# A change to a kernel

A Trainium2 kernel in raw Bass for eight cores. Each change is traced through the code before it is run; then its result is given, and at the end why.

## The inputs

From the reference program:

~~~python
kernel_name = 'mk_macaron_d1_jaxref_1024_02a5f0'
def setup_inputs(seed: int = 0):
    np.random.seed(seed)
    _w = jnp.asarray
    def _L0_attn_setup():
        import jax, jax.numpy as jnp
        import numpy as np
        D_MODEL = 1024
        N_HEADS = 16
        HEAD_DIM = D_MODEL // N_HEADS
        key = jax.random.key(seed)
        ks = jax.random.split(key, 9)
        B, T = (2, 2048)
        s = 1.0 / np.sqrt(D_MODEL)
        x = jax.random.normal(ks[0], (B, T, D_MODEL), dtype=jnp.float32)
        Wq = jax.random.uniform(ks[1], (D_MODEL, D_MODEL), jnp.float32, -s, s)
        bq = jax.random.uniform(ks[2], (D_MODEL,), jnp.float32, -s, s)
        Wk = jax.random.uniform(ks[3], (D_MODEL, D_MODEL), jnp.float32, -s, s)
        bk = jax.random.uniform(ks[4], (D_MODEL,), jnp.float32, -s, s)
        Wv = jax.random.uniform(ks[5], (D_MODEL, D_MODEL), jnp.float32, -s, s)
        bv = jax.random.uniform(ks[6], (D_MODEL,), jnp.float32, -s, s)
        Wp = jax.random.uniform(ks[7], (D_MODEL, D_MODEL), jnp.float32, -s, s)
        bp = jax.random.uniform(ks[8], (D_MODEL,), jnp.float32, -s, s)
        return {'x': x, 'Wq': Wq, 'bq': bq, 'Wk': Wk, 'bk': bk, 'Wv': Wv, 'bv': bv, 'Wp': Wp, 'bp': bp}
    _L0_attn_in = _L0_attn_setup()
    def _L0_ffn_setup():
        import jax, jax.numpy as jnp
        import numpy as np
        E = 8
        K = 2
        D = 1024
        B, N = (4, 4096)
        DC = 512
        key = jax.random.key(seed)
        ks = jax.random.split(key, 6)
        x = jax.random.normal(ks[0], (B, N, D), jnp.float32)
        cond = jax.random.normal(ks[1], (B, N, DC), jnp.float32)
        mask = jnp.ones((B, N), jnp.float32)
        W_shared = jax.random.normal(ks[2], (D, D), jnp.float32) * 0.02
        W_expert = jax.random.normal(ks[3], (D, D), jnp.float32) * 0.02
        W_gate = jax.random.normal(ks[4], (D, E - 1), jnp.float32) * 0.02
        bias = jnp.zeros((D,), jnp.float32)
        return dict(x=x, cond=cond, mask=mask, W_shared=W_shared, W_expert=W_expert, W_gate=W_gate, bias=bias)
    _L0_ffn_in = _L0_ffn_setup()
    _d = {
        "L0_attn_x": _L0_attn_in["x"],
        "L0_attn_Wq": _L0_attn_in["Wq"],
        "L0_attn_bq": _L0_attn_in["bq"],
        "L0_attn_Wk": _L0_attn_in["Wk"],
        "L0_attn_bk": _L0_attn_in["bk"],
        "L0_attn_Wv": _L0_attn_in["Wv"],
        "L0_attn_bv": _L0_attn_in["bv"],
        "L0_attn_Wp": _L0_attn_in["Wp"],
        "L0_attn_bp": _L0_attn_in["bp"],
        "L0_ffn_cond": _L0_ffn_in["cond"],
        "L0_ffn_mask": _L0_ffn_in["mask"],
        "L0_ffn_W_shared": _L0_ffn_in["W_shared"],
        "L0_ffn_W_expert": _L0_ffn_in["W_expert"],
        "L0_ffn_W_gate": _L0_ffn_in["W_gate"],
        "L0_ffn_bias": _L0_ffn_in["bias"],
    }
    _x0 = _d["L0_attn_x"]
    _d["L0_attn_x"] = jax.random.normal(jax.random.fold_in(jax.random.key(seed), 1), (16, 2048, 1024), dtype=_x0.dtype)
    del _x0
    return _d
~~~

## The kernel

This version passes the check below. Parts that the changes do not touch are left out, as marked.

~~~python
import contextlib
import numpy as np
import concourse.bass as bass
import concourse.mybir as mybir
from concourse.bass_utils import run_bass_kernel_spmd
F32 = mybir.dt.float32
BF16 = mybir.dt.bfloat16
AF = mybir.ActivationFunctionType
ALU = mybir.AluOpType
AX = mybir.AxisListType
D = 1024
SEQ = 2048
NSEQ = 2
NCHUNK = 8
NTILE = 32
DCN = 8
HPN = 8
EPS = 1e-5
SCALE = 0.125
BOUND = -0.55 * SCALE
NXA = 6
NXC = 12
NXN = 4
NQK = 4
NVT = 3
NST = 6
QUADS = [(i // 4, i % 4, hp, j, i * HPN + hp) for i in range(NCHUNK) for hp in range(HPN)
         for j in range(0, 4 * (i % 4) + 4, 2)]
NQUAD = len(QUADS)
NUNIT = NCHUNK * HPN
START = [0] * (NUNIT + 1)
DIAG = [0] * (NQUAD + 1)
for _k, _q in enumerate(QUADS):
    START[_q[4] + 1] = _k + 1
    DIAG[_k + 1] = DIAG[_k] + (_q[3] >= 4 * _q[1])
LAG = 2
RING = 10240
LOC, PRED = [], []
for _u in range(NUNIT):
# ... lines 40 to 47 left out
    PRED.append(_best[0])
def is_end(k):
    return 0 <= k < NQUAD and k + 1 == START[QUADS[k][4] + 1]
def is_diag(k):
    return 0 <= k < NQUAD and DIAG[k + 1] > DIAG[k]
def is_full(k):
    return 0 <= k < NQUAD and QUADS[k][3] < 4 * QUADS[k][1]
FULL = [0] * (NQUAD + 1)
for _k in range(NQUAD):
    FULL[_k + 1] = FULL[_k] + is_full(_k)
def k_off(c, j):
    return max(0, j - 4 * c) * 128
WSLOT = [j % 14 for j in range(32)] + [4, 5, 6, 7, 8, 9, 0, 1] + [7, 8, 9, 8, 9, 9, 14, 15]
WUSE = [sum(WSLOT[i] == WSLOT[j] for i in range(j)) for j in range(48)]
WPREV = [max([-1] + [i for i in range(j) if WSLOT[i] == WSLOT[j]]) for j in range(48)]
ON_POOL = (17, 19, 21, 23)
def ffn_order(l, i):
    out = []
    for t in range(4):
        for h in range(2):
            out.append(("f", l, 4 * i + t, h))
        if t:
            out.append(("sx", l, 4 * i + t - 1))
    out.append(("sx", l, 4 * i + 3))
    return out
def qkv_order(i):
    return ([("q", i, hp) for hp in range(HPN)] + [("k", i, hp) for hp in range(HPN)]
            + [("v", 4 * i + t, h) for t in range(4) for h in range(2)])
# ... lines 76 to 79 left out
    def one_cast():
        if cast:
            j = cast.pop(0)
            o.extend([("wc", j)] + [("wl", k) for k in range(40) if WPREV[k] == j])
    def ws(j):
        o.extend([("ws", j)] + [("wl", k) for k in range(40) if WPREV[k] == 2 * j or WPREV[k] == 2 * j + 1])
# ... lines 86 to 253 left out
HEAVY = ("q", "k", "v", "f", "p")
DIRECT = NUNIT - 2
def loaded_by(i):
    return min(HPN * i + HPN, DIRECT) - 1
def step_cols(k):
    c, j = QUADS[k][1], QUADS[k][3]
    return [512 - k_off(c, j + m) for m in range(2)]
def valued(k):
    if k >= NQUAD:
        return [k - LAG]
    m = k - START[QUADS[k][4]]
    if m < 2:
        return [k - LAG] if k >= LAG else []
    return [] if m % 2 else [k - LAG, k - LAG + 1]
def scalar_work(k):
    w = sum(250 + 1.68 * n for n in step_cols(k)) if k < NQUAD else 0
    return w + 1230 * is_end(k - LAG - 1)
def tensor_work(k):
    n = 0.42 * sum(step_cols(k)) if k < NQUAD else 0
    v = valued(k)
    return 240 + n + 120 * bool(v) + 0.62 * sum(sum(step_cols(q)) for q in v)
MATMUL = 213
NDC = 8
def make_order():
# ... lines 278 to 281 left out
    def loads():
        nonlocal loaded
        while loaded < NUNIT and START[loaded + 1] <= avail and START[PRED[loaded] + 1] <= max(0, k - LAG):
            out.append(("al", loaded))
            loaded += 1
    heavy = [e[0] in HEAVY for e in other]
    first = other.index(("v", 3, 1))
    end = len(other) - 1
# ... lines 290 to 293 left out
    total = sum(heavy[first + 1:end + 1])
    ready = [sum(heavy[first + 1:other.index(("v", 4 * i + 3, 1)) + 1]) + 6 for i in range(NCHUNK)]
    elapsed = need = 0
    ends, stores = [], []
    p = hold = wait = pend = 0
    def step():
        nonlocal k, elapsed, need
        out.append(("qd", k))
        v = k - LAG
        if is_end(v):
            out.append(("oe", QUADS[v][4]))
            ends.append(QUADS[v][4])
        if is_diag(k - 1):
            out.append(("mk", k - 1))
        if is_full(k - 1):
            out.append(("ps", k - 1))
        elapsed = tensor_work(k) + min(max(0, elapsed - need), 500)
        need = 2500
        if k < NQUAD:
            slow = 0
            for i in range(QUADS[k][4] // HPN, NCHUNK):
                until = ready[i + 1] if i + 1 < NCHUNK else total
                todo = range(k, START[HPN * (i + 1)])
                ahead = max(1, until - p) * NDC * MATMUL + sum(tensor_work(q) for q in todo)
                slow = max(slow, ahead / sum(scalar_work(q) for q in todo))
            need = scalar_work(k) * slow
        k += 1
        loads()
    def spread():
        u = ends.pop(0)
        out.append(("bc", u))
        stores.append([u, 2])
    for n, e in enumerate(other):
        if e[0] == "ol":
            while loaded_by(e[1]) not in stored:
                if ends:
                    spread()
                elif stores:
                    u = stores.pop(0)[0]
                    out.append(("os", u))
                    stored.add(u)
# ... lines 335 to 339 left out
        if n > first:
# ... lines 341 to 346 left out
            for m in range(NDC):
                free = NQUAD <= k < NQUAD + LAG or k < avail and (hold < 0 or k < before)
                if ends:
                    if not m and elapsed >= 2400 and (not free or elapsed + 4 * MATMUL >= need):
                        spread()
                        if free:
                            step()
                elif free and elapsed >= need and m not in (1, NDC - 1):
# ... lines 355 to 365 left out
        if e[0] == "v" and e[1] % 4 == 3 and e[2] == 1:
            pend, wait = START[HPN * (e[1] // 4) + HPN], 2 if e[1] > 3 else 5
            hold, before = wait + 4, START[HPN * (e[1] // 4)]
    while ends or stores:
        if ends:
            spread()
        out.append(("os", stores.pop(0)[0]))
    return out
ORDER = make_order()
def by_dma(e):
    return e[0] == "t" and (e[1], e[2] // 4) not in ((0, 0), (0, 1), (1, 0), (2, NCHUNK - 1))
SHARED = {}
EARLY = [0] * 8
_uses = [0] * 8
_banks = (6, 7, 0, 1, 2, 3, 4)
_turn = 0
for _e in ORDER:
    if _e[0] == "pt":
        _e = _e[1]
    if _e == ("qd", 0):
        EARLY = list(_uses)
        _banks = (6, 7)
    elif _e == ("oe", NUNIT - 1):
        _banks = (6, 7, 0, 1, 2, 3, 4, 5)
    if _e[0] in ("bb", "t", "ga", "f", "q", "k", "v", "n", "b2", "bc", "p") and not by_dma(_e) and _e not in SHARED:
        _b = _banks[_turn % len(_banks)]
        _turn += 1
        SHARED[_e] = (_b, _uses[_b])
        _uses[_b] += 1
ATTENDED = {_e for _e in ORDER[ORDER.index(("oe", NUNIT - 1)):] if _e in SHARED}
ON_DVE = {("t", 0, 4), ("t", 0, 5)} | {("t", 1, _n) for _n in range(4)}
ON_ACT = {("a", 0, _n) for _n in range(4, 8)} | {("a", 1, _n) for _n in range(3)}
XNUSE = {}
for _e in ORDER:
    if _e[0] == "a":
        XNUSE[_e] = len(XNUSE)
XNENTRY = {v: k for k, v in XNUSE.items()}
TDMA = {}
for _e in ORDER:
# ... lines 405 to 407 left out
RCOUNT = {}
_n = [0, 0, 0]
for _e in ORDER:
    if _e[0] in ("r", "rt"):
# ... lines 412 to 414 left out
def x_home(n):
    return (n, 0) if n < 8 else ((n - 8) % NXA, (n - 8) // NXA + 1)
def qk_n(i, hp, is_k):
    return 16 * i + 8 * is_k + hp
def build_program():
    nc = bass.Bass("TRN2", target_bir_lowering=False, dynamic_dma_scratch_size=4096)
    x_in = nc.dram_tensor("x", [NSEQ * SEQ, D], F32, kind="ExternalInput").ap()
    out = nc.dram_tensor("out", [NSEQ * SEQ, D], F32, kind="ExternalOutput").ap()
    wts = nc.dram_tensor("wts", [2, 4, 128, D], F32, kind="ExternalInput").ap()
    wte = nc.dram_tensor("wte", [2, 4, 128, D], F32, kind="ExternalInput").ap()
    wtq = nc.dram_tensor("wtq", [D, D], F32, kind="ExternalInput").ap()
    wtk = nc.dram_tensor("wtk", [D, D], F32, kind="ExternalInput").ap()
    wtv = nc.dram_tensor("wtv", [D, D], F32, kind="ExternalInput").ap()
    wtp = nc.dram_tensor("wtp", [D, D], F32, kind="ExternalInput").ap()
    wg = nc.dram_tensor("wg", [128, DCN, 7], F32, kind="ExternalInput").ap()
    b_q = nc.dram_tensor("b_q", [128, DCN], F32, kind="ExternalInput").ap()
    b_k = nc.dram_tensor("b_k", [128, DCN], F32, kind="ExternalInput").ap()
    b_v = nc.dram_tensor("b_v", [1, D], F32, kind="ExternalInput").ap()
    b_p = nc.dram_tensor("b_p", [1, D], F32, kind="ExternalInput").ap()
    b_f = nc.dram_tensor("b_f", [1, D], F32, kind="ExternalInput").ap()
    x1d = nc.dram_tensor("x1d", [NTILE, 128, D], F32, kind="Internal").ap()
    qd = nc.dram_tensor("qd", [NSEQ, HPN, 128, SEQ], BF16, kind="Internal").ap()
    kd = nc.dram_tensor("kd", [NSEQ, HPN, 128, SEQ], BF16, kind="Internal").ap()
    vd = nc.dram_tensor("vd", [NSEQ, HPN, 128, 16, 128], BF16, kind="Internal").ap()
    od = nc.dram_tensor("od", [NCHUNK, HPN, 128, 512], BF16, kind="Internal").ap()
    with contextlib.ExitStack() as st:
        def sb(name, shape, dt):
            return st.enter_context(nc.sbuf_tensor(name, shape, dt))
        def sem(name):
            return st.enter_context(nc.semaphore(name))
        WF = sb("WF", [128, DCN, D], BF16)
        WP = sb("WP", [128, DCN, D], BF16)
        WQKV = sb("WQKV", [128, 3, DCN, D], BF16)
        WGT = sb("WGT", [128, DCN, 7], BF16)
        WGS = sb("WGS", [128, DCN, 7], F32)
        BQ = sb("BQ", [128, DCN], F32)
        BK = sb("BK", [128, DCN], F32)
        BV = sb("BV", [128, D], BF16)
        BP = sb("BP", [128, D], BF16)
        BF = sb("BF", [128, D], BF16)
        TRI = sb("TRI", [128, 128], BF16)
        IDE = sb("IDE", [128, 128], BF16)
        ONES = sb("ONES", [128, 128], BF16)
        SEL = sb("SEL", [128, 2, 128], BF16)
        BD = sb("BD", [128, 2, 32], BF16)
        ATT = sb("ATT", [128, NST * 2 * D], BF16)
        PT = sb("PT", [128, 2, 4, 512], BF16)
        OS = sb("OS", [128, 2, 512], F32)
        DSB = sb("DSB", [128, 2, 512], BF16)
        PSB = sb("PSB", [128, 4, 2, 512], BF16)
        RR = sb("RR", [128, 2, 512], F32)
        OTT = sb("OTT", [128, 2, 512], BF16)
        XC = sb("XC", [128, NXA, D], F32)
        XN = sb("XN", [128, NXN, D], BF16)
        XT1 = sb("XT1", [128, DCN, 512], BF16)
        XT2 = sb("XT2", [128, 2, DCN, 512], BF16)
        QKS = sb("QKS", [128, NQK, 512], BF16)
        SQ = sb("SQ", [128, 8, 512], BF16)
        VST = sb("VST", [128, NVT, D], BF16)
        BNS = sb("BNS", [128, 8, 12], F32)
        MV = sb("MV", [128, 3, 2, 4, 2], F32)
        LV = sb("LV", [128, 3, 4], F32)
        RS = sb("RS", [128, 3, 2, 4], F32)
        NGM = sb("NGM", [128, 4], F32)
        NMR = sb("NMR", [128, 4], F32)
        GM = sb("GM", [128, 4], F32)
        GD = sb("GD", [128, 4, 8], F32)
        GE = sb("GE", [128, 4, 8], F32)
        G8 = sb("G8", [128, 4, 8], F32)
        GT = sb("GT", [128, 4], F32)
        GR = sb("GR", [128, 4], F32)
        GW = sb("GW", [128, 4, 2], F32)
        GG = sb("GG", [128, 2, 4], F32)
        NQN = sb("NQN", [128, 2, NCHUNK], F32)
        NM = sb("NM", [128, 1], F32)
        NV = sb("NV", [128, 1], F32)
        DG = sb("DG", [128, 128], BF16)
        MB = sb("MB", [128, NCHUNK, 4, 2], F32)
        PS = st.enter_context(nc.psum_tensor("PS", [128, 8, 512], F32))
        S_BANK, O_BANK, D_BANK = 0, 4, 5
        XCC = WQKV[:, 1:3, :, :].bitcast(F32).rearrange("p a c f -> p (a c) f").rearrange(
            "p (n m) f -> p n (m f)", n=8)
        XP = PT[:, :, :, :].bitcast(F32).rearrange("p a b f -> p a (b f)")
        STG = ATT[:, :].bitcast(F32).rearrange("p (n f) -> p n f", n=NST)
        STP = WP[:, :, :].bitcast(F32).rearrange("p c f -> p (c f)").rearrange("p (n f) -> p n f", n=4)
        STV = WQKV[:, 2, :, :].bitcast(F32).rearrange("p c f -> p (c f)").rearrange("p (n f) -> p n f", n=4)
        ROWS = [RR[0:1, :, :].rearrange("p c f -> p (c f)"), OS[0:1, :, :].rearrange("p c f -> p (c f)"),
                SQ[0:1, 0:4, :].bitcast(F32).rearrange("p c f -> p (c f)")]
        CASTS = [DSB[0:1, :, :].rearrange("p c f -> p (c f)"), OTT[0:1, :, :].rearrange("p c f -> p (c f)"),
                 VST[0:1, 2, :]]
        BROAD = [BF, BV, BP]
        def piece(j):
            b = WSLOT[j]
            if b < NST:
                return STG[:, b, :]
            if b >= 14:
                return XC[:, b - 14, :]
            return STP[:, b - 6, :] if b < 10 else STV[:, b - 10, :]
        def xt(l, i):
            if l == 0 and i != 1:
                return XT1[:, :, :]
            return XT2[:, i % 2, :, :]
        def xtile(l, n):
            b = x_home(n)[0] if l < 2 else n % NXC
            if b < NXA:
                return XC[:, b, :]
            return XP[:, b - NXA, :] if l < 2 else XCC[:, b - NXA, :]
        def otc(i):
            return XT1[:, :, :] if i % 2 == 0 else WQKV[:, 0, :, 0:512]
        def qtile(u):
            return ATT[:, LOC[u][0]:LOC[u][0] + 512]
        def ktile(u):
            return ATT[:, LOC[u][0] + 512:(LOC[u][0] + LOC[u][1] + 512) // 2]
        def vtile(u):
            return ATT[:, (LOC[u][0] + LOC[u][1] + 512) // 2:LOC[u][1]]
        def ptile(k):
            if k % 3 < 2:
                return PT[:, k % 3, :, :]
            return ATT[:, RING:RING + 2048].rearrange("p (a f) -> p a f", a=4)
        def diagonal(p, off):
            q = p[:, :, off:off + 128].rearrange("p (m h) f -> p m h f", h=2)
            a = [list(d) for d in q.ap]
            a[1][0] += 128
            return bass.AP(tensor=q.tensor, offset=q.offset, ap=a)
        def sbank(e):
            return PS[:, SHARED[e][0], :]
        g_c = sem("g_const")
# ... lines 542 to 544 left out
        v_c = sem("v_const")
# ... lines 546 to 558 left out
        p_qk = sem("p_scores")
        p_pv = sem("p_values")
        p_ds = sem("p_sums")
        v_ch = sem("v_chain")
# ... lines 563 to 566 left out
        v_mk = sem("v_mask")
        v_ps = sem("v_pairsum")
        v_oe = sem("v_oevac")
        v_ds = sem("v_sums")
# ... lines 571 to 581 left out
        g_wc = sem("g_wcast")
        def filled(e, entry):
            b, m = SHARED[entry]
            e.wait_ge(p_sh[b], m + 1)
        def read_out(e, entry):
            b, m = SHARED[entry]
            e.wait_ge(r_sh[b], m + 1)
        def transposed(e, entry):
            if entry in TDMA:
                b, m = TDMA[entry]
                e.wait_ge(d_t[b], 16 * m)
            else:
                read_out(e, entry)
        def was_filled(instr, entry):
            instr.then_inc(p_sh[SHARED[entry][0]], 1)
        def was_read(instr, entry):
            instr.then_inc(r_sh[SHARED[entry][0]], 1)
        def old_tile_free(e, entry):
            l, n = entry[1], entry[2]
            i, t = divmod(n, 4)
            if t == 0 and l == 0 and i > 1:
                filled(e, ("f", 0, n - 1, 1))
            if t == 0 and l == 1 and i == 1:
                filled(e, ("f", 0, 7, 1))
            if t == 0 and l and i >= 2:
                filled(e, ("v", 4 * (i - 2) + 3, 1) if l == 1 else ("f", 1, 4 * (i - 2) + 3, 1))
            if t == 0 and l == 2 and i < 2:
                filled(e, ("v", NTILE - 1, 1))
            return xt(l, i)[:, :, t * 128:(t + 1) * 128]
        def summed(e, j):
            e.wait_ge(v_ws, j + 1 - 2 * (j > 5) - (j - 3) * (3 < j < 6))
            if j > 3:
                e.wait_ge(g_ws, min(2, j - 3))
        def sum_pieces(e, j):
            h, m = divmod(j, 4)
            a, b = 2 * j, 2 * j + 1
            for p in (a, b):
                e.wait_ge(d_wl[WSLOT[p]], 16 * (WUSE[p] + 1))
            return e.tensor_tensor(WF[:, 2 * m:2 * m + 2, h * 512:(h + 1) * 512],
                                   piece(a).rearrange("p (c f) -> p c f", c=2),
                                   piece(b).rearrange("p (c f) -> p c f", c=2), ALU.add)
        def cast(e, j):
            m = sum(p <= j for p in ON_POOL)
            if j - 15 - m:
                e.wait_ge(a_wc, j - 15 - m)
            if m:
                e.wait_ge(g_wc, m)
        def cast_piece(e, j, copy):
            w, dc = divmod(j - 16, 8)
            dst = WP[:, dc, :] if w == 3 else WQKV[:, w, dc, :]
            if j == 32 or j >= 40:
                cast(e, j - 1)
            e.wait_ge(d_wl[WSLOT[j]], 16 * (WUSE[j] + 1))
            return copy(dst, piece(j))
# ... lines 636 to 648 left out
        def store_qk(e, en):
            i, hp = en[1], en[2]
            m = qk_n(i, hp, en[0] == "k")
            dst = qd if en[0] == "q" else kd
            read_out(e, en)
            e.dma_start(out=dst[i // 4, hp, :, (i % 4) * 512:(i % 4 + 1) * 512],
                        in_=QKS[:, m % NQK, :]).then_inc(d_qk[m % NQK], 16)
        def store_v(e, en):
            m = en[1]
            read_out(e, ("v", m, 0))
            read_out(e, en)
            e.dma_start(out=vd[m // 16, :, :, m % 16, :].rearrange("h p f -> p h f"),
                        in_=VST[:, m % NVT, :].rearrange("p (h f) -> p h f", h=HPN)).then_inc(d_v[m % NVT], 16)
        def gpsimd_program(e):
            n = 0
            def const(instr):
                nonlocal n
                instr.then_inc(g_c, 1)
                n += 1
                e.wait_ge(g_c, n)
# ... lines 669 to 672 left out
            const(e.affine_select(out=IDE[:, :], in_=IDE[:, :], compare_op=ALU.not_equal,
                                  fill=1.0, base=0, pattern=[[-1, 128]], channel_multiplier=1))
            const(e.memset(ONES[:, :], 1.0))
            const(e.memset(SEL[:, :, :], 0.0))
            const(e.memset(SEL[0:64, 0, 0:64], 1.0 / 32))
            const(e.memset(SEL[64:128, 0, 64:128], 1.0 / 32))
            const(e.memset(SEL[0:32, 1, 0:64], 1.0 / 32))
            const(e.memset(SEL[64:96, 1, 64:128], 1.0 / 32))
            const(e.memset(BD[:, :, :], 0.0))
            for b in range(2):
                const(e.memset(BD[0:64, b, 2 * b:2 * b + 1], 1.0))
# ... lines 684 to 686 left out
            def add_bias(x, b):
                for f in range(0, D, 256):
                    i = e.tensor_tensor(x[:, f:f + 256], x[:, f:f + 256], b[:, f:f + 256], ALU.add)
                return i
            for en in ORDER:
# ... lines 692 to 719 left out
                elif en[0] == "bc":
# ... lines 721 to 728 left out
                    for h in range(2):
                        f = slice(256 * h, 256 * h + 256)
                        m = e.tensor_tensor(to[:, f], OS[:, u % 2, f], RR[:, u % 2, f], ALU.mult)
                    m.then_inc(g_ot, 1)
        G_CONST = 16
        def sync_program(e):
            for en in ORDER:
# ... lines 736 to 773 left out
                elif en[0] == "al":
# ... lines 775 to 785 left out
                    if PRED[u] >= 0:
                        e.wait_ge(p_pv, START[PRED[u] + 1])
                    w = (c + 1) * 512
                    e.dma_start(out=qtile(u), in_=qd[s, hp, :, c * 512:w]).then_inc(d_al[u % 4], 16)
                    e.dma_start(out=ktile(u), in_=kd[s, hp, :, 0:w]).then_inc(d_al[u % 4], 16)
                    e.dma_start(out=vtile(u).rearrange("p (j f) -> p j f", f=128),
                                in_=vd[s, hp, :, 0:4 * c + 4, :]).then_inc(d_al[u % 4], 16)
                elif en[0] == "t" and en in TDMA:
                    l, n = en[1], en[2]
# ... lines 795 to 798 left out
                elif en[0] == "os" and en[1] < DIRECT:
                    u = en[1]
                    e.wait_ge(g_ot, u + 1)
                    e.dma_start(out=od[u // HPN, u % HPN], in_=OTT[:, u % 2, :]).then_inc(d_os[u % 2], 16)
                elif en[0] == "ol":
                    i = en[1]
# ... lines 805 to 830 left out
        def tensor_program(e):
            e.wait_ge(g_c, G_CONST)
            after = set()
            def bank_free(en):
                b, m = SHARED[en]
                if m:
                    e.wait_ge(r_sh[b], m)
                if en in ATTENDED and b < S_BANK + 4 and b not in after:
                    e.wait_ge(a_ex, 2 * NQUAD)
                elif en in ATTENDED and b in (O_BANK, D_BANK) and b not in after:
                    e.wait_ge(v_oe, NUNIT)
                if en in ATTENDED:
                    after.add(b)
            def scores(k):
                s, c, hp, j, u = QUADS[k]
                q, kk = qtile(u), ktile(u)
                if k == START[u]:
                    e.wait_ge(d_al[u % 4], 48 * (u // 4 + 1))
                for m in range(2):
                    off = k_off(c, j + m)
                    if k:
                        e.wait_ge(a_ex, 2 * (k - 1) + m + 1)
                    else:
                        for h in range(2):
                            e.wait_ge(r_sh[S_BANK + 2 * m + h], EARLY[S_BANK + 2 * m + h])
                    for h in range(2):
                        i = e.matmul(PS[:, S_BANK + 2 * m + h, off:512],
                                     kk[64 * h:64 * h + 64, (j + m) * 128:(j + m + 1) * 128],
                                     q[64 * h:64 * h + 64, off:512],
                                     start=True, stop=True)
                    i.then_inc(p_qk, 1)
            def values(k):
                s, c, hp, j, u = QUADS[k]
                end = 4 * c + 3
                vv = vtile(u)
                e.wait_ge(a_ex, 2 * k + 2)
                if is_diag(k):
                    e.wait_ge(v_mk, DIAG[k + 1])
                if j == 0:
                    if u:
                        e.wait_ge(v_oe, u)
                    else:
                        e.wait_ge(r_sh[O_BANK], EARLY[O_BANK])
                for m in range(2):
                    off = k_off(c, j + m)
                    v = (j + m) * 128
                    for g in range(4):
                        i = e.matmul(PS[32 * g:32 * g + 32, O_BANK, off:512],
                                     vv[:, v + 32 * g:v + 32 * g + 32], ptile(k)[:, 2 * m + g // 2, off:512],
                                     start=(j + m == 0), stop=(j + m == end))
                if is_full(k):
                    i.then_inc(p_pv, 1)
                    return
                for m in range(2):
                    off = k_off(c, j + m)
                    for h in range(2):
                        g = 2 * h + (m if c else 0)
                        i = e.matmul(PS[32 * g:32 * g + 32, D_BANK, off:512], ONES[:, 0:32],
                                     ptile(k)[:, 2 * m + h, off:512],
                                     start=(j == 0 and c == 0 and m == 0),
                                     stop=(j + m >= end - (1 if c else 0)))
                i.then_inc(p_pv, 1)
            def sums(k):
                e.wait_ge(v_ps, FULL[k + 1])
                for h in range(2):
                    for q in (k - 1, k):
                        g = 2 * h + q % 2
                        i = e.matmul(PS[32 * g:32 * g + 32, D_BANK, :], ONES[:, 0:32], PSB[:, FULL[q] % 4, h, :],
                                     start=(QUADS[k - 1][3] == 0), stop=False)
                i.then_inc(p_ds, 1)
            done = {}
            late = []
            def product(en, upto):
                kind = en[0]
                begin = done.get(en, 0)
                done[en] = upto
                if not begin:
                    bank_free(en)
                if kind in ("q", "k"):
                    i, hp = en[1], en[2]
                    w = int(kind == "k")
                    if not begin and hp == 0:
                        for t in range(4):
                            transposed(e, ("t", 1, 4 * i + t))
                        if i == 0:
                            cast(e, 31 if w else 23)
                else:
                    n, h = en[-2], en[-1]
                    i, t = divmod(n, 4)
                if kind == "v" and n == 0 and h == 0 and not begin:
                    cast(e, 39)
                if kind == "p" and not begin:
                    if t == 0 and h == 0:
                        e.wait_ge(d_ol[i % 2], 16 * (i // 2 + 1))
                    if n == 0 and h == 0:
                        cast(e, 47)
                for dc in range(begin, upto):
                    if kind == "f":
                        if en[1] == 0 and n == 0 and dc % 2 == 0:
                            summed(e, 4 * h + dc // 2)
                        a = xt(2 * en[1], i)[:, dc, t * 128:(t + 1) * 128]
                        b = WF[:, dc, h * 512:(h + 1) * 512]
                    elif kind == "v":
                        a = XT2[:, i % 2, dc, t * 128:(t + 1) * 128]
                        b = WQKV[:, 2, dc, h * 512:(h + 1) * 512]
                    elif kind == "p":
                        if n == NTILE - 4 and h == 0 and dc >= DIRECT % HPN:
                            e.wait_ge(g_ot, NUNIT + dc - HPN + 1)
                        a = otc(i)[:, dc, t * 128:(t + 1) * 128]
                        b = WP[:, dc, h * 512:(h + 1) * 512]
                    else:
                        a = WQKV[:, w, dc, hp * 128:(hp + 1) * 128]
                        b = XT2[:, i % 2, dc, :]
                    m = e.matmul(sbank(en), a, b, start=(dc == 0), stop=(dc == DCN - 1))
                if upto == DCN:
                    was_filled(m, en)
            for en in ORDER:
                kind = en[0]
                if kind == "qd":
# ... lines 950 to 952 left out
                    if late and valued(k):
                        sums(late.pop())
                    for v in valued(k):
                        values(v)
                    if is_full(valued(k)[-1] if valued(k) else -1):
                        late.append(valued(k)[-1])
# ... lines 959 to 978 left out
                elif kind == "ga":
                    l, i = en[1], en[2]
                    x = xt(2 * l, i)
                    bank_free(en)
                    if l == 0 and i == 0:
                        e.wait_ge(v_c, 2)
# ... lines 985 to 1000 left out
                elif kind == "b2":
                    s = en[1]
                    bank_free(en)
                    e.wait_ge(v_dg, s + 1)
                    was_filled(e.matmul(sbank(en)[:, 0:128], ONES[:, :], DG[:, :], start=True, stop=True), en)
                elif kind == "bc":
                    u = en[1]
                    bank_free(en)
                    e.wait_ge(v_ds, u + 1)
                    was_filled(e.matmul(sbank(en), SEL[:, 0 if u // HPN % 4 else 1, :], DSB[:, u % 2, :],
                                        start=True, stop=True), en)
        def vector_program(e):
            nch = 0
            def step(instr):
                nonlocal nch
                instr.then_inc(v_ch, 1)
                nch += 1
                e.wait_ge(v_ch, nch)
            def half_stats(l, n, h):
                i, t = divmod(n, 4)
                b = n % 8
                m = e.bn_stats(BNS[:, b, 6 * h:6 * h + 6], xtile(l, n)[:, h * 512:(h + 1) * 512])
                if h:
                    step(m)
                    e.bn_aggr(MV[:, l, i % 2, t, :], BNS[:, b, :]).then_inc(v_s[l], 1)
            e.memset(PS[:, D_BANK, :], 0.0).then_inc(v_c, 1)
            for en in ORDER:
# ... lines 1028 to 1033 left out
                elif kind == "bc0":
                    e.wait_ge(d_g, 16)
                    e.tensor_copy(WGT[:, :, :], WGS[:, :, :]).then_inc(v_c, 1)
                elif kind == "s1":
                    read_out(e, ("f", 0) + en[1:])
# ... lines 1039 to 1126 left out
                elif kind == "ps":
                    k = en[1]
                    e.wait_ge(a_ex, 2 * k + 2)
                    if FULL[k] >= 4:
                        e.wait_ge(p_ds, FULL[k] // 2 - 1)
                    p = ptile(k)
                    e.tensor_tensor(PSB[:, FULL[k] % 4, :, :], p[:, 0:2, :], p[:, 2:4, :], ALU.add).then_inc(v_ps, 1)
                elif kind == "oe":
                    u = en[1]
                    e.wait_ge(p_pv, START[u + 1])
                    if u >= 2:
                        e.wait_ge(g_ot, u - 1)
                        filled(e, ("bc", u - 2))
                    e.tensor_copy(DSB[:, u % 2, :], PS[:, D_BANK, :]).then_inc(v_ds, 1)
                    e.tensor_copy(OS[:, u % 2, :], PS[:, O_BANK, :]).then_inc(v_oe, 1)
                elif kind == "p":
                    n, h = en[1], en[2]
# ... lines 1144 to 1149 left out
        def scalar_program(e):
            nch = 0
            for en in ORDER:
# ... lines 1153 to 1160 left out
                elif kind == "br":
                    r = en[1]
                    if r:
                        e.wait_ge(d_b, 16 * 4)
                        e.copy(CASTS[r], ROWS[r]).then_inc(a_br, 1)
                    else:
                        e.wait_ge(d_f, 16)
                        e.activation(CASTS[0], ROWS[0], AF.Copy, scale=0.5).then_inc(a_br, 1)
                elif kind == "bb":
                    r, h = en[1], en[2]
# ... lines 1171 to 1218 left out
                elif kind == "qd" and en[1] < NQUAD:
# ... lines 1220 to 1223 left out
                    for m in range(2):
# ... lines 1225 to 1230 left out
                        if k > LAG:
                            e.wait_ge(p_pv, k - LAG)
                        if k > LAG and FULL[k - LAG]:
                            e.wait_ge(v_ps, FULL[k - LAG])
                        e.activation(ptile(k)[:, 2 * m:2 * m + 2, off:512],
                                     PS[:, S_BANK + 2 * m:S_BANK + 2 * m + 2, off:512], AF.Exp,
                                     bias=MB[:, u // HPN, hp % 4, hp // 4:hp // 4 + 1], scale=SCALE).then_inc(a_ex, 1)
                elif kind == "bc":
                    u = en[1]
# ... lines 1240 to 1246 left out
        EPSC = EPS
# ... lines 1248 to 1254 left out
_NC_CACHE = {}
def _get_nc():
    if "nc" not in _NC_CACHE:
        _NC_CACHE["nc"] = build_program()
    return _NC_CACHE["nc"]
# ... lines 1260 to 1285 left out
def kernel(**inputs):
    return run_sharded(inputs["L0_attn_x"], inputs)
~~~

## The check

Each version is built for the chip and then run in the instruction-level simulator with its race detector on. The run must end, and the outputs must be finite and agree with the reference within bounds. A version can fail by a data race, a semaphore race, a deadlock, NaN or inf, wrong values, a read of memory that it has not written, or a refusal by the build. The simulator fills memory that was never written with NaN and refuses most reads of bytes that still belong to an earlier tile.

## Change 1, to the kernel above

~~~diff
--- before.py
+++ after.py
@@ -55,6 +55,12 @@
 FULL = [0] * (NQUAD + 1)
 for _k in range(NQUAD):
     FULL[_k + 1] = FULL[_k] + is_full(_k)
+def is_first_diag(k):
+    return is_diag(k) and not is_end(k)
+QUSE = []
+for _u in range(NUNIT):
+    _c = _u // HPN % 4
+    QUSE += [1 + sum(1 for _v in range(_u) if _v // HPN % 4)] * _c
 def k_off(c, j):
     return max(0, j - 4 * c) * 128
 WSLOT = [j % 14 for j in range(32)] + [4, 5, 6, 7, 8, 9, 0, 1] + [7, 8, 9, 8, 9, 9, 14, 15]
@@ -267,11 +273,13 @@
     return [] if m % 2 else [k - LAG, k - LAG + 1]
 def scalar_work(k):
     w = sum(250 + 1.68 * n for n in step_cols(k)) if k < NQUAD else 0
-    return w + 1230 * is_end(k - LAG - 1)
+    return w + 1230 * is_end(k - LAG)
 def tensor_work(k):
     n = 0.42 * sum(step_cols(k)) if k < NQUAD else 0
     v = valued(k)
-    return 240 + n + 120 * bool(v) + 0.62 * sum(sum(step_cols(q)) for q in v)
+    d = [q for q in v if is_diag(q)]
+    w = sum(216 * QUADS[q][1] for q in d if is_first_diag(q)) + sum(0.42 * sum(step_cols(q)) for q in d)
+    return 240 + n + 120 * bool(v) + 0.42 * sum(sum(step_cols(q)) for q in v) + w
 MATMUL = 213
 NDC = 8
 def make_order():
@@ -294,15 +302,16 @@
     total = sum(heavy[first + 1:end + 1])
     ready = [sum(heavy[first + 1:other.index(("v", 4 * i + 3, 1)) + 1]) + 6 for i in range(NCHUNK)]
     elapsed = need = 0
-    ends, stores = [], []
+    stores = []
     p = hold = wait = pend = 0
     def step():
         nonlocal k, elapsed, need
         out.append(("qd", k))
         v = k - LAG
         if is_end(v):
-            out.append(("oe", QUADS[v][4]))
-            ends.append(QUADS[v][4])
+            u = QUADS[v][4]
+            out.extend([("oe", u), ("bc", u)])
+            stores.append([u, 3])
         if is_diag(k - 1):
             out.append(("mk", k - 1))
         if is_full(k - 1):
@@ -319,16 +328,10 @@
             need = scalar_work(k) * slow
         k += 1
         loads()
-    def spread():
-        u = ends.pop(0)
-        out.append(("bc", u))
-        stores.append([u, 2])
     for n, e in enumerate(other):
         if e[0] == "ol":
             while loaded_by(e[1]) not in stored:
-                if ends:
-                    spread()
-                elif stores:
+                if stores:
                     u = stores.pop(0)[0]
                     out.append(("os", u))
                     stored.add(u)
@@ -346,12 +349,7 @@
                 loads()
             for m in range(NDC):
                 free = NQUAD <= k < NQUAD + LAG or k < avail and (hold < 0 or k < before)
-                if ends:
-                    if not m and elapsed >= 2400 and (not free or elapsed + 4 * MATMUL >= need):
-                        spread()
-                        if free:
-                            step()
-                elif free and elapsed >= need and m not in (1, NDC - 1):
+                if free and elapsed >= need and m not in (1, NDC - 1):
                     if m:
                         out.append(("pt", e, m))
                     step()
@@ -366,9 +364,7 @@
         if e[0] == "v" and e[1] % 4 == 3 and e[2] == 1:
             pend, wait = START[HPN * (e[1] // 4) + HPN], 2 if e[1] > 3 else 5
             hold, before = wait + 4, START[HPN * (e[1] // 4)]
-    while ends or stores:
-        if ends:
-            spread()
+    while stores:
         out.append(("os", stores.pop(0)[0]))
     return out
 ORDER = make_order()
@@ -377,16 +373,20 @@
 SHARED = {}
 EARLY = [0] * 8
 _uses = [0] * 8
-_banks = (6, 7, 0, 1, 2, 3, 4)
+_banks = (5, 6, 7, 0, 1, 2, 3, 4)
 _turn = 0
 for _e in ORDER:
     if _e[0] == "pt":
         _e = _e[1]
     if _e == ("qd", 0):
         EARLY = list(_uses)
-        _banks = (6, 7)
+        _banks = (5, 6, 7)
     elif _e == ("oe", NUNIT - 1):
-        _banks = (6, 7, 0, 1, 2, 3, 4, 5)
+        _banks = (5, 6, 7, 0, 1, 2, 3, 4)
+    if _e[0] == "qd":
+        for _q in valued(_e[1]):
+            if is_first_diag(_q):
+                _e = ("bc", QUADS[_q][4])
     if _e[0] in ("bb", "t", "ga", "f", "q", "k", "v", "n", "b2", "bc", "p") and not by_dma(_e) and _e not in SHARED:
         _b = _banks[_turn % len(_banks)]
         _turn += 1
@@ -455,13 +455,12 @@
         TRI = sb("TRI", [128, 128], BF16)
         IDE = sb("IDE", [128, 128], BF16)
         ONES = sb("ONES", [128, 128], BF16)
-        SEL = sb("SEL", [128, 2, 128], BF16)
         BD = sb("BD", [128, 2, 32], BF16)
         ATT = sb("ATT", [128, NST * 2 * D], BF16)
         PT = sb("PT", [128, 2, 4, 512], BF16)
         OS = sb("OS", [128, 2, 512], F32)
-        DSB = sb("DSB", [128, 2, 512], BF16)
-        PSB = sb("PSB", [128, 4, 2, 512], BF16)
+        PSB = sb("PSB", [128, 2, 512], BF16)
+        QSB = sb("QSB", [128, 4, 2, 512], BF16)
         RR = sb("RR", [128, 2, 512], F32)
         OTT = sb("OTT", [128, 2, 512], BF16)
         XC = sb("XC", [128, NXA, D], F32)
@@ -491,7 +490,7 @@
         DG = sb("DG", [128, 128], BF16)
         MB = sb("MB", [128, NCHUNK, 4, 2], F32)
         PS = st.enter_context(nc.psum_tensor("PS", [128, 8, 512], F32))
-        S_BANK, O_BANK, D_BANK = 0, 4, 5
+        S_BANK, O_BANK = 0, 4
         XCC = WQKV[:, 1:3, :, :].bitcast(F32).rearrange("p a c f -> p (a c) f").rearrange(
             "p (n m) f -> p n (m f)", n=8)
         XP = PT[:, :, :, :].bitcast(F32).rearrange("p a b f -> p a (b f)")
@@ -500,7 +499,7 @@
         STV = WQKV[:, 2, :, :].bitcast(F32).rearrange("p c f -> p (c f)").rearrange("p (n f) -> p n f", n=4)
         ROWS = [RR[0:1, :, :].rearrange("p c f -> p (c f)"), OS[0:1, :, :].rearrange("p c f -> p (c f)"),
                 SQ[0:1, 0:4, :].bitcast(F32).rearrange("p c f -> p (c f)")]
-        CASTS = [DSB[0:1, :, :].rearrange("p c f -> p (c f)"), OTT[0:1, :, :].rearrange("p c f -> p (c f)"),
+        CASTS = [PSB[0:1, :, :].rearrange("p c f -> p (c f)"), OTT[0:1, :, :].rearrange("p c f -> p (c f)"),
                  VST[0:1, 2, :]]
         BROAD = [BF, BV, BP]
         def piece(j):
@@ -558,6 +557,7 @@
         r_sh = [sem("r_sh%d" % i) for i in range(8)]
         p_qk = sem("p_scores")
         p_pv = sem("p_values")
+        p_ov = sem("p_output")
         p_ds = sem("p_sums")
         v_ch = sem("v_chain")
         v_ws = sem("v_wsum")
@@ -567,7 +567,7 @@
         v_mk = sem("v_mask")
         v_ps = sem("v_pairsum")
         v_oe = sem("v_oevac")
-        v_ds = sem("v_sums")
+        v_qs = sem("v_quadsum")
         v_dg = sem("v_diag")
         a_ch = sem("a_chain")
         a_wc = sem("a_wcast")
@@ -592,6 +592,12 @@
                 e.wait_ge(d_t[b], 16 * m)
             else:
                 read_out(e, entry)
+        def attended(e, k):
+            u = QUADS[k][4]
+            if is_end(k):
+                filled(e, ("bc", u))
+            else:
+                e.wait_ge(p_pv, k + 1 - u)
         def was_filled(instr, entry):
             instr.then_inc(p_sh[SHARED[entry][0]], 1)
         def was_read(instr, entry):
@@ -673,11 +679,6 @@
             const(e.affine_select(out=IDE[:, :], in_=IDE[:, :], compare_op=ALU.not_equal,
                                   fill=1.0, base=0, pattern=[[-1, 128]], channel_multiplier=1))
             const(e.memset(ONES[:, :], 1.0))
-            const(e.memset(SEL[:, :, :], 0.0))
-            const(e.memset(SEL[0:64, 0, 0:64], 1.0 / 32))
-            const(e.memset(SEL[64:128, 0, 64:128], 1.0 / 32))
-            const(e.memset(SEL[0:32, 1, 0:64], 1.0 / 32))
-            const(e.memset(SEL[64:96, 1, 64:128], 1.0 / 32))
             const(e.memset(BD[:, :, :], 0.0))
             for b in range(2):
                 const(e.memset(BD[0:64, b, 2 * b:2 * b + 1], 1.0))
@@ -730,7 +731,7 @@
                         f = slice(256 * h, 256 * h + 256)
                         m = e.tensor_tensor(to[:, f], OS[:, u % 2, f], RR[:, u % 2, f], ALU.mult)
                     m.then_inc(g_ot, 1)
-        G_CONST = 16
+        G_CONST = 11
         def sync_program(e):
             for en in ORDER:
                 if en[0] == "wl" and en[1] < 48:
@@ -784,7 +785,7 @@
                     if u == 0:
                         cast(e, 39)
                     if PRED[u] >= 0:
-                        e.wait_ge(p_pv, START[PRED[u] + 1])
+                        attended(e, START[PRED[u] + 1] - 1)
                     w = (c + 1) * 512
                     e.dma_start(out=qtile(u), in_=qd[s, hp, :, c * 512:w]).then_inc(d_al[u % 4], 16)
                     e.dma_start(out=ktile(u), in_=kd[s, hp, :, 0:w]).then_inc(d_al[u % 4], 16)
@@ -837,7 +838,7 @@
                     e.wait_ge(r_sh[b], m)
                 if en in ATTENDED and b < S_BANK + 4 and b not in after:
                     e.wait_ge(a_ex, 2 * NQUAD)
-                elif en in ATTENDED and b in (O_BANK, D_BANK) and b not in after:
+                elif en in ATTENDED and b == O_BANK and b not in after:
                     e.wait_ge(v_oe, NUNIT)
                 if en in ATTENDED:
                     after.add(b)
@@ -880,26 +881,33 @@
                                      start=(j + m == 0), stop=(j + m == end))
                 if is_full(k):
                     i.then_inc(p_pv, 1)
-                    return
+                elif is_end(k):
+                    i.then_inc(p_ov, 1)
+            def sums(k):
+                s, c, hp, j, u = QUADS[k]
+                first = is_first_diag(k)
+                bank = sbank(("bc", u))
+                if first:
+                    bank_free(("bc", u))
+                    for q in range(c):
+                        n = FULL[START[u]] // 2 + q
+                        e.wait_ge(v_qs, n + 1)
+                        for g in range(4):
+                            i = e.matmul(bank[32 * g:32 * g + 32, :], ONES[:, 0:32], QSB[:, n % 4, g // 2, :],
+                                         start=(q == 0), stop=False)
+                    if c:
+                        i.then_inc(p_ds, 1)
                 for m in range(2):
                     off = k_off(c, j + m)
-                    for h in range(2):
-                        g = 2 * h + (m if c else 0)
-                        i = e.matmul(PS[32 * g:32 * g + 32, D_BANK, off:512], ONES[:, 0:32],
-                                     ptile(k)[:, 2 * m + h, off:512],
-                                     start=(j == 0 and c == 0 and m == 0),
-                                     stop=(j + m >= end - (1 if c else 0)))
-                i.then_inc(p_pv, 1)
-            def sums(k):
-                e.wait_ge(v_ps, FULL[k + 1])
-                for h in range(2):
-                    for q in (k - 1, k):
-                        g = 2 * h + q % 2
-                        i = e.matmul(PS[32 * g:32 * g + 32, D_BANK, :], ONES[:, 0:32], PSB[:, FULL[q] % 4, h, :],
-                                     start=(QUADS[k - 1][3] == 0), stop=False)
-                i.then_inc(p_ds, 1)
+                    for g in range(4):
+                        i = e.matmul(bank[32 * g:32 * g + 32, off:512], ONES[:, 0:32],
+                                     ptile(k)[:, 2 * m + g // 2, off:512],
+                                     start=(first and c == 0 and m == 0), stop=(not first and m == 1))
+                if first:
+                    i.then_inc(p_pv, 1)
+                else:
+                    was_filled(i, ("bc", u))
             done = {}
-            late = []
             def product(en, upto):
                 kind = en[0]
                 begin = done.get(en, 0)
@@ -950,12 +958,10 @@
                     k = en[1]
                     if k < NQUAD:
                         scores(k)
-                    if late and valued(k):
-                        sums(late.pop())
                     for v in valued(k):
                         values(v)
-                    if is_full(valued(k)[-1] if valued(k) else -1):
-                        late.append(valued(k)[-1])
+                        if is_diag(v):
+                            sums(v)
                 elif kind == "pt":
                     product(en[1], en[2])
                 elif kind in HEAVY:
@@ -981,7 +987,7 @@
                     x = xt(2 * l, i)
                     bank_free(en)
                     if l == 0 and i == 0:
-                        e.wait_ge(v_c, 2)
+                        e.wait_ge(v_c, 1)
                     for t in range(4):
                         transposed(e, ("t", 2 * l, 4 * i + t))
                         for dc in range(DCN):
@@ -1003,12 +1009,6 @@
                     bank_free(en)
                     e.wait_ge(v_dg, s + 1)
                     was_filled(e.matmul(sbank(en)[:, 0:128], ONES[:, :], DG[:, :], start=True, stop=True), en)
-                elif kind == "bc":
-                    u = en[1]
-                    bank_free(en)
-                    e.wait_ge(v_ds, u + 1)
-                    was_filled(e.matmul(sbank(en), SEL[:, 0 if u // HPN % 4 else 1, :], DSB[:, u % 2, :],
-                                        start=True, stop=True), en)
         def vector_program(e):
             nch = 0
             def step(instr):
@@ -1023,7 +1023,6 @@
                 if h:
                     step(m)
                     e.bn_aggr(MV[:, l, i % 2, t, :], BNS[:, b, :]).then_inc(v_s[l], 1)
-            e.memset(PS[:, D_BANK, :], 0.0).then_inc(v_c, 1)
             for en in ORDER:
                 kind = en[0]
                 if kind == "st":
@@ -1127,17 +1126,26 @@
                 elif kind == "ps":
                     k = en[1]
                     e.wait_ge(a_ex, 2 * k + 2)
-                    if FULL[k] >= 4:
-                        e.wait_ge(p_ds, FULL[k] // 2 - 1)
                     p = ptile(k)
-                    e.tensor_tensor(PSB[:, FULL[k] % 4, :, :], p[:, 0:2, :], p[:, 2:4, :], ALU.add).then_inc(v_ps, 1)
+                    q = FULL[k] // 2
+                    if FULL[k] % 2 == 0:
+                        if q >= 4:
+                            e.wait_ge(p_ds, QUSE[q - 4])
+                        to = QSB[:, q % 4, :, :]
+                    else:
+                        if q:
+                            e.wait_ge(v_qs, q)
+                        to = PSB[:, :, :]
+                    e.tensor_tensor(to, p[:, 0:2, :], p[:, 2:4, :], ALU.add).then_inc(v_ps, 1)
+                    if FULL[k] % 2:
+                        e.wait_ge(v_ps, FULL[k] + 1)
+                        e.tensor_tensor(QSB[:, q % 4, :, :], QSB[:, q % 4, :, :], PSB[:, :, :],
+                                        ALU.add).then_inc(v_qs, 1)
                 elif kind == "oe":
                     u = en[1]
-                    e.wait_ge(p_pv, START[u + 1])
+                    e.wait_ge(p_ov, u + 1)
                     if u >= 2:
                         e.wait_ge(g_ot, u - 1)
-                        filled(e, ("bc", u - 2))
-                    e.tensor_copy(DSB[:, u % 2, :], PS[:, D_BANK, :]).then_inc(v_ds, 1)
                     e.tensor_copy(OS[:, u % 2, :], PS[:, O_BANK, :]).then_inc(v_oe, 1)
                 elif kind == "p":
                     n, h = en[1], en[2]
@@ -1229,7 +1237,7 @@
                             e.wait_ge(d_x1[6], 16)
                             e.wait_ge(d_x1[7], 16)
                         if k > LAG:
-                            e.wait_ge(p_pv, k - LAG)
+                            attended(e, k - LAG - 1)
                         if k > LAG and FULL[k - LAG]:
                             e.wait_ge(v_ps, FULL[k - LAG])
                         e.activation(ptile(k)[:, 2 * m:2 * m + 2, off:512],
~~~

### Trace

**Step 1. Hunks in order.**
- `is_first_diag`, `QUSE`: a helper, and a per-quad-sum release count.
- `scalar_work`, `tensor_work`: pacing estimates, so `ORDER` changes.
- `make_order`: `ends` and `spread` go. `("oe", u), ("bc", u)` are emitted together. The store countdown becomes 3.
- Bank allocator: bank 5 joins the pool. `("bc", u)` takes its bank at the first diagonal step.
- SBUF: `SEL` and `DSB` go. `PSB` becomes [128,2,512], `QSB` [128,4,2,512] is new, and `CASTS[0]` moves to `PSB`.
- Semaphores: `p_ov` and `v_qs` are new, `v_ds` goes. `p_pv` now skips unit ends, and `attended` covers them.
- `G_CONST` 16 to 11.
- `al` and `qd` waits go through `attended`.
- Tensor: `sums` writes the `bc` bank directly. The `SEL` matmul is removed.
- `v_c` loses one increment.
- Vector: `ps` forms pair sums, then quad sums. `oe` copies only `O_BANK`.

**Step 2. p_pv arithmetic.** A unit has 2c+2 steps. `values` increments `p_pv` on each full step, and `sums` does so on the first diagonal. The end step increments only `p_ov` and, through `was_filled(i, ("bc", u))`, `p_sh`. So after a non-end step k the count is k+1 less the u earlier ends. Unit 0: step 0 gives 1, step 1 gives none. Unit 1: step 2 must give 2, and 2+1-1=2. `e.wait_ge(p_pv, k + 1 - u)` agrees. For an end step, `filled` waits on the last ones-matmul, which follows the value matmuls; the Trainium skill's TensorE page says matmuls complete in program order.

**Step 3. P tile reuse.** Exp of k overwrites `ptile(k)`, last used by k-3. `attended(e, k - LAG - 1)` names k-3, whose diagonal `sums` reads precede the increment. The vector read of a full step is covered by `v_ps >= FULL[k - LAG]`. Is k-3 issued before scores of k+1 need this Exp? At m=0 of a unit, k-3 was valued at or before k-2. At m=1, k-3 is the first diagonal, valued at m=0. At m=2 it is the end, valued at m=1. No cycle arises here.

**Step 4. Quad sums.** Unit with c=1, its full steps having FULL=0 and 1: q=0. The even step writes `QSB[:,0]`, and `v_ps` becomes 1. The odd step writes `PSB`; `e.wait_ge(v_ps, FULL[k] + 1)` waits for 2, then adds and raises `v_qs` to 1. The tensor engine waits for n+1=1. The next odd write waits `v_qs >= q`, so `PSB` is not overwritten early. At q=4 the slot is 0 again, and the wait is `QUSE[0]`=1, the number of sum groups done through that unit. For c=3 with quads n..n+2, q=n+2 needs quad n-2 of the previous unit, whose `sums` is issued at `qd START[u]`; the `ps` of that quad comes later in the order. The last entry behaves likewise.

**Step 5. Values of the sum.** `QSB[:, n % 4, g // 2, :]` holds head g//2 summed over both m. Diagonals use `2 * m + g // 2`. All 32 rows of group g receive the full key sum, so each head fills 64 rows, as `SEL` with 1/32 produced. With c=0, `start` comes at m=0, off 0, all 512 columns, in each quadrant. With c>0 it comes at q=0, full width. The other matmuls accumulate. No rows are left unwritten, so the removed memset of `D_BANK` feeds nothing.

**Step 6. Output bank.** `oe` waits `p_ov >= u+1`, and OS reuse waits `g_ot >= u-1`. The next unit's j=0 waits `v_oe >= u`. The removed waits on `bc` u-2 guarded only `DSB`, which is gone.

**Step 7. Constants.** Five `SEL` memsets leave: 16-5=11. The `ga` wait of 1 now means the `WGT` copy, the one printed `v_c` increment left. `CASTS[0]` in `PSB`: Scalar writes it early, and vector's first write follows an `a_ex` wait far later in Scalar's stream. Part of `bb` is left out, so its reader's order is not fully shown. SBUF shrinks.

**Step 8. Allocation against issue order.** The map is made when `qd` k has a first diagonal in `valued(k)`. Only m=0 of the next unit (or k=NQUAD) has one, and there `valued` holds one element. `bank_free(("bc", u))` is called at that same tensor position. `("bc", 63)` falls in `ATTENDED`, but its bank is from 5, 6, 7, so neither extra wait applies, and adding it to `after` harms nothing. `EARLY` is captured before the pool shrinks, so scores and output still wait for the early readers of banks 0 to 4.

**Step 9. Open group on a rotating bank.** The `bc` group stays open from `qd START[u+1]` to the next `qd`. With three banks, a third new shared entry begun between them would take the same bank and wait for a read that needs the later `qd`: a deadlock. How many fit? For c=0, scalar work is 500+1.68·896=2005. Tensor work at that step is 240+376+120+376+376, about 1490. With at most 28 products ahead in chunk 0, ahead is about 65000 over 35040, slow about 1.9, need about 3700. About 2200 remains, about 11 matmuls of 213: at most two new products. For c=3, need is close to elapsed, so about one. A third entry would need a small entry such as `n`, `ga` or `b2` among them; where those sit is partly left out. This stays a possible fault, not a shown one.

**Step 10. Can a hold stretch the window?** `k < before` and `k < avail` stop at unit boundaries, before `qd START`, when no `bc` is open. Inside the window the next step belongs to the same unit, so neither stop applies.

**Step 11. Loads.** `al` waits `filled(bc, PRED)`. `loads` admits it only once START[PRED+1] <= k-2, after the tensor entry that fills it. Query, key and value tiles are no longer read then.

**Step 12. Weighing.** Counts, slots, flags and tile reuse close on printed lines. The riskiest new access is the `bc` bank held open over two steps. The printed pacing keeps new products to two, within three banks, while the small entries' positions are unseen. The forecast is a pass, with deadlock at that bank as the main alternative.

Verdict before the run: it passes the check (chance of passing: 66 in 100).

### Result

The version passed the check. It also gave the right result on a Trainium2 chip.

## Why change 1 passed

A near version deadlocked:

~~~text
DeadlockException: Deadlock detected!
simulate(): machine quiescent with 5 timeline(s) still parked — deadlock:
  Core 0: ACT waits for PE, PE waits for ACT.
  Core 0: ACT is stuck at I-15140 (EventSemaphore, just before kernel.py:1237): p_values (Sem197) is 2 and must be >= 3. PE I-1040 (Matmult, kernel.py:897) would add 1, but comes 45 instructions after I-995, where PE is stuck; 253 more instructions would add to it.
  Core 0: PE is stuck at I-995 (EventSemaphore, just before kernel.py:946): r_sh6 (Sem194) is 12 and must be >= 13. ACT I-15146 (Activation, kernel.py:1246) would add 1, but comes 6 instructions after I-15140, where ACT is stuck; 135 more instructions would add to it.
[cut]
~~~

From that version to this one:

~~~diff
--- before.py
+++ after.py
@@ -593,4 +593,10 @@
             else:
                 read_out(e, entry)
+        def attended(e, k):
+            u = QUADS[k][4]
+            if is_end(k):
+                filled(e, ("bc", u))
+            else:
+                e.wait_ge(p_pv, k + 1 - u)
         def was_filled(instr, entry):
             instr.then_inc(p_sh[SHARED[entry][0]], 1)
@@ -780,5 +786,5 @@
                         cast(e, 39)
                     if PRED[u] >= 0:
-                        e.wait_ge(p_pv, START[PRED[u] + 1])
+                        attended(e, START[PRED[u] + 1] - 1)
                     w = (c + 1) * 512
                     e.dma_start(out=qtile(u), in_=qd[s, hp, :, c * 512:w]).then_inc(d_al[u % 4], 16)
@@ -1232,5 +1238,5 @@
                             e.wait_ge(d_x1[7], 16)
                         if k > LAG:
-                            e.wait_ge(p_pv, k - LAG)
+                            attended(e, k - LAG - 1)
                         if k > LAG and FULL[k - LAG]:
                             e.wait_ge(v_ps, FULL[k - LAG])
~~~

The change moves the `p_pv` increment off each unit's end step: `values` gives it on full steps, `sums` on the first diagonal, while the end step raises only `p_ov` and `was_filled(i, ("bc", u))`. So `p_pv` no longer equals the step count, and every wait that meant "step k attended" had to change. `attended` does this: `e.wait_ge(p_pv, k + 1 - u)` for a non-end step, `filled(e, ("bc", u))` for an end.

The near version kept `e.wait_ge(p_pv, k - LAG)`. Unit 0 (c=0) has steps 0 and 1; step 1 adds nothing and step 2 makes the count 2. For k=5 that wait asks 3. Step 3 is unit 1's end and adds nothing, so the third increment is step 4's, valued only at `("qd", 6)`, where `scores(6)` first waits for this very Exp of step 5. The message agrees: `p_values` is 2 and must be >= 3 on ACT. PE is parked at I-995 on `r_sh6`, whose increment is ACT's I-15146, six instructions behind the stuck wait; PE's next `p_pv` increment lies 45 instructions past I-995. The corrected wait for k=5 names step 2, unit 1, count 2+1-1=2, already reached. The rule comes from the code and the message: a threshold must count the increments actually issued. The other `p_pv` wait, in `al`, is replaced the same way.

The trace in hindsight. The forecast was right. Step 2 decided it: it counted `p_pv` without the end steps and matched `k + 1 - u`; step 3 carried it to the Exp wait. One sentence of step 3 is false: at m=0 of a unit that follows a c=0 unit, k-3 is an end step and is valued at k-1, not at or before k-2 (for k=4 it is step 1, valued at `("qd", 3)`). That still comes before the scores of k+1, so the conclusion of step 3 stands. Step 9's 35040 counts eight unit ends, but `is_end(k - LAG)` holds for only seven of the sixteen steps, so the sum is about 33810; its estimate barely moves. Step 9 rested on rough pacing figures and the left-out positions of small entries such as `n` and `ga`; step 7 left the reader of `PSB` as `CASTS[0]` partly open because of left-out lines. The pass settles both for this order: no deadlock over banks 5, 6 and 7, and no race on `PSB` in the simulator. Step 9's possible deadlock did not occur in the passing version.

To carry over. When a change drops a semaphore's increment on some steps or moves it to another semaphore, recompute every wait on it for the first few steps, and give the steps that no longer count a wait of their own.
